# A change to a kernel

A Trainium2 kernel in raw Bass. Each change is traced through the code before it is run; then its result is given, and at the end why.

## The inputs

The reference program's inputs, by name, type and shape:

~~~text
x: float32 [1250, 512]
src: int32 [40000]
dst: int32 [40000]
edge_weight: float32 [40000]
L0_gnn_W_self: float32 [512, 512]
L0_gnn_W_neigh: float32 [512, 512]
L0_gnn_bias: float32 [512]
L0_gnn_gamma: float32 [512]
L0_gnn_beta: float32 [512]
L0_mix_Wq: float32 [512, 512]
L0_mix_bq: float32 [512]
L0_mix_Wk: float32 [512, 512]
L0_mix_bk: float32 [512]
L0_mix_Wv: float32 [512, 512]
L0_mix_bv: float32 [512]
L0_mix_Wo: float32 [512, 512]
L0_mix_bo: float32 [512]
L0_mix_W1: float32 [512, 256]
L0_mix_b1: float32 [256]
L0_mix_W2: float32 [256, 512]
L0_mix_b2: float32 [512]
L0_mix_g1: float32 [512]
L0_mix_be1: float32 [512]
L0_mix_g2: float32 [512]
L0_mix_be2: float32 [512]
L0_ffn_Wg: float32 [512, 16]
L0_ffn_bg: float32 [16]
L0_ffn_We: float32 [16, 512, 512]
L0_ffn_be: float32 [16, 512]
L1_gnn_W_conv: float32 [512, 128]
L1_gnn_b_conv: float32 [128]
L1_gnn_W_lin: float32 [128, 512]
L1_gnn_b_lin: float32 [512]
L1_mix_Wq: float32 [512, 512]
L1_mix_bq: float32 [512]
L1_mix_Wk: float32 [512, 512]
L1_mix_bk: float32 [512]
L1_mix_Wv: float32 [512, 512]
L1_mix_bv: float32 [512]
L1_mix_Wo: float32 [512, 512]
L1_mix_bo: float32 [512]
L1_mix_temperature: float32 [1]
L1_ffn_ln_g: float32 [512]
L1_ffn_ln_b: float32 [512]
L1_ffn_w_r: float32 [8, 512]
L1_ffn_b_r: float32 [8]
L1_ffn_W1: float32 [8, 512, 2048]
L1_ffn_b1: float32 [8, 2048]
L1_ffn_W2: float32 [8, 2048, 512]
L1_ffn_b2: float32 [8, 512]
~~~

## The kernel

This version passes the check below. Parts that the changes do not touch are left out, as marked.

~~~python
import math
from contextlib import ExitStack, contextmanager
import concourse.bass as bass
from concourse import mybir
ALU = mybir.AluOpType
ACT = mybir.ActivationFunctionType
F32 = mybir.dt.float32
F32R = mybir.dt.float32r
I32 = mybir.dt.int32
U32 = mybir.dt.uint32
BF16 = mybir.dt.bfloat16
AX_X = mybir.AxisListType.X
P = 128
D = 512
KD = D // P
NODES = 1250
NT = 125
T = NODES // NT
# ... lines 19 to 23 left out
BUCKET = 32
NB = -(-NODES // BUCKET)
# ... lines 26 to 28 left out
CHUNKS = GROUP // P
SLOTS_PER_P = NG * CHUNKS
ONE_HOT = T * BUCKET
DST = NB * BUCKET
SECTION = 40
# ... lines 34 to 36 left out
BANK = SECTION // BANKS
EXPERTS_0 = 16
EXPERTS = 8
DFF = 2048
GCN = 128
# ... lines 42 to 45 left out
        self.before, self.done, self.round, self.per_round = 0, 0, None, 0
# ... lines 47 to 55 left out
    def link(self, instruction):
        self.step(instruction)
        self.settle()
    @contextmanager
    def rounds(self, n, per_round):
        self.before, self.done = self.before + self.done, 0
# ... lines 62 to 65 left out
        self.before, self.done, self.round = self.before + n * per_round, 0, None
def staggered(steps, per_round, first, second, third, n=T, ways=2):
# ... lines 68 to 96 left out
def tile(a, t):
    return a[0:NT, t, :] if isinstance(t, int) else a[0:NT, bass.ds(t, 1), :].squeeze(1)
def column(a, t):
    return a[0:NT, t:t + 1] if isinstance(t, int) else a[0:NT, bass.ds(t, 1)]
# ... lines 101 to 104 left out
class Memory:
# ... lines 106 to 109 left out
    def sb(self, name, shape, dtype=F32):
        return self.stack.enter_context(self.nc.sbuf_tensor(self.prefix + name, shape, dtype))
    def psum(self, name, shape, dtype=F32):
        return self.stack.enter_context(self.nc.psum_tensor(self.prefix + name, shape, dtype))
# ... lines 114 to 123 left out
class Norm:
    def __init__(self, m, name):
        self.stats = m.sb(name + "_stats", [P, T, 6])
        self.mean, self.diff, self.var, self.std, self.rstd = (
            m.sb(f"{name}_{n}", [P, T]) for n in ("mean", "diff", "var", "std", "rstd"))
# ... lines 129 to 138 left out
    def variance(self, nc, steps, t=None):
        v = nc.vector
        mean, diff, var, std, rstd = (a[0:NT, :] if t is None else column(a, t)
# ... lines 142 to 164 left out
class Positions:
# ... lines 166 to 172 left out
        for buffer in (work[:].rearrange("p u d -> p (u d)"), work2[:].rearrange("p u d -> p (u d)"),
                       turned[:].rearrange("p u k n -> p (u k n)")):
# ... lines 175 to 180 left out
        self.before, self.ones = m.sb("before_h", [P, P], BF16), m.sb("ones_h", [P, P], BF16)
# ... lines 182 to 186 left out
        self.groups, self.groups_i, self.first, self.last = (
            m.sb("groups", [NB, 1]), m.sb("groups_i", [NB, 1], I32), m.sb("first", [NB, 1]), m.sb("last", [NB, 1]))
# ... lines 189 to 196 left out
    def section(self, a, n, j):
        at = n * SECTION + j * BANK
# ... lines 199 to 259 left out
    def bases(self, nc, dve, c, g):
# ... lines 261 to 274 left out
        v.tensor_tensor(self.base_h[:, 0, :], self.base, self.base_h[:, 1, :], ALU.subtract).then_inc(s["base_made"], 1)
# ... lines 276 to 278 left out
        v.tensor_copy(g.group_offset[0:1, :], self.table).then_inc(s["taken"], 2)
# ... lines 280 to 285 left out
    def ranks(self, nc, dve, c, g):
        s, v, r = self.s, nc.vector, slice(0, NT)
        for n in range(SECTIONS):
            at = slice(n * SECTION, (n + 1) * SECTION)
# ... lines 290 to 295 left out
            v.reduce_sum(rank.rearrange("p (j e) -> p j e", j=BANKS), self.chosen[r].rearrange("p j b e -> p j e b"),
                         AX_X).then_inc(s["taken"], 1)
            dve.wait_ge(s["taken"], n + 3)
# ... lines 299 to 305 left out
    def count(self, pe, g):
# ... lines 307 to 317 left out
        for n in range(SECTIONS):
            pe.wait_ge(s["taken"], n + 1 if n > 1 else 2)
# ... lines 320 to 327 left out
        self.x, self.xn = None, m.sb("xn_rows", [P, T, D])
        self.ones, self.ident = m.sb("ones", [P, P]), m.sb("ident", [P, P])
        self.before, self.iota = m.sb("before", [P, P]), m.sb("iota", [P, ONE_HOT])
# ... lines 331 to 344 left out
def load_matrix(sp, buffer, matrix, arrived):
    sp.dma_start(buffer[:], matrix.rearrange("(k p) n -> p k n", p=P)).then_inc(arrived, 16)
def load_row(sp, buffer, vector, arrived):
    sp.dma_start(buffer[:], vector.partition_broadcast(P)).then_inc(arrived, 16)
class Cut:
    def __init__(self, arena):
        self.arena, self.used = arena, 0
    def take(self, *shape):
        size = math.prod(shape)
        part = self.arena[:, self.used:self.used + size]
# ... lines 355 to 358 left out
            return part.rearrange("p (a b) -> p a b", a=shape[0])
        return part.rearrange("p (a b c) -> p a b c", a=shape[0], b=shape[1])
# ... lines 361 to 366 stand in the diff
        work, work2, wo, w1, w2, mixed_w = (cut.take(*shape) for shape in (
            (2, D), (2, D), (KD, D), (KD, 2 * P), (2, D), (KD, D)))
        kv_t, k_sum, q_sum, b2 = cut.take(KD, P), cut.take(D), cut.take(D), cut.take(D)
        assert cut.used <= 2 * T * DST
        w = {n: m.sb(n, [P, KD, D]) for n in ("Wq", "Wk", "Wv")}
        w["Wo"] = wo
        rows = {n: m.sb(n, [P, D]) for n in ("bq", "bk", "bv", "be1")}
        rows["b2"] = b2
        after = Cut(arena[:, 2 * T * DST + T * D:])
# ... lines 376 to 378 left out
        turned = m.sb("turned", [P, 2, KD, NT])
# ... lines 380 to 383 left out
        n1, n2, n3 = Norm(m, "n1"), Norm(m, "n2"), Norm(m, "n3")
        banks = m.psum("banks", [P, 8, D])
        ps_t = banks[:, 0:2, :]
# ... lines 387 to 400 left out
        def _(sp):
            positions.load(sp, A, g)
            for n in ("Wq", "Wk", "Wv"):
# ... lines 404 to 409 stand in the diff
            sp.dma_start(b1[:], A["L0_mix_b1"].rearrange("(k p) -> p k", p=P), allow_slow_non_contiguous=True).then_inc(s["weights"], 16)
            sp.wait_ge(positions.s["made"], 9)
            sp.dma_start(g.slot_rows.rearrange("(n p) d -> p n d", p=P),
# ... lines 413 to 419 stand in the diff
            sp.wait_ge(s["q_out"], T + 1)
            load_matrix(sp, w["Wq"], A["L0_gnn_W_neigh"], s["late_weights"])
            load_matrix(sp, w["Wk"], A["L0_gnn_W_self"], s["late_weights"])
            load_row(sp, rows["bq"], A["L0_gnn_bias"], s["late_weights"])
# ... lines 424 to 434 left out
        def _(dve):
# ... lines 436 to 443 left out
            n1.all_stats(nc, c, g.x)
            n1.variance(nc, c)
            with c.rounds(T // 2, 2) as j:
                for u in range(2):
                    t = j * 2 + u
                    c.step(n1.apply(nc, tile(g.xn, t), tile(g.x, t), t))
# ... lines 450 to 456 stand in the diff
                c.link(v.tensor_tensor(work[r, u, :], work[r, u, :], rows["g1"][r, :], ALU.mult))
                v.tensor_tensor(work[r, u, :], work[r, u, :], rows["be1"][r, :], ALU.add).then_inc(s["in_ready"], 1)
            def add_biases(t, u):
# ... lines 460 to 465 stand in the diff
            def dots(sink_to, source_to):
# ... lines 467 to 523 left out
            def attended(t, u):
                dve.wait_ge(s["d_done"], t + 3)
                c.link(v.tensor_tensor(work2[r, u, :], out(ps_b), rows["bo"][r, :], ALU.add))
                v.tensor_tensor(tile(v_, t), work2[r, u, :], tile(g.xn, t), ALU.add).then_inc(s["d_out"], 1)
# ... lines 528 to 537 left out
                c.link(v.tensor_tensor(work2[r, u, :], tile(v_, t), rows["b2"][r, :], ALU.add))
# ... lines 539 to 546 left out
        def _(act):
# ... lines 548 to 550 left out
            def copy_turned(done, ready, used, t, u):
                act.wait_ge(done, t + 3)
                act.wait_ge(used, t + 1)
                nc.scalar.copy(turned[:, u].rearrange("p k n -> p (k n)"), ps_t[:, u, 0:KD * NT]).then_inc(ready, 1)
            def evacuate(t, u):
                copy_turned(s["turned_out"], s["turned_ready"], s["v_done"], t, u)
# ... lines 557 to 562 left out
            def side(t):
# ... lines 564 to 566 left out
                nc.scalar.copy(turned[:, u].rearrange("p k n -> p (k n)"), ps_t[:, u, 0:KD * NT]).then_inc(s["side_ready"], 1)
                if t >= 2:
                    act.wait_ge(s[f"side_stored{u}"], 32 * (t // 2))
                for i, ps in enumerate((ps_a, ps_b)):
                    act.wait_ge(s["side_done"], 2 * t + i + 1)
                    nc.scalar.copy(side_out[0:NT, 2 * u + i, :], ps[0:NT, :]).then_inc(s["side_copied"], 1)
# ... lines 573 to 577 left out
            for i in range(KD):
                act.wait_ge(s["mix_done"], i + 1)
                nc.scalar.copy(mixed_w[:, i, :], (ps_b, ps_c)[i % 2]).then_inc(s["mix_out"], 1)
# ... lines 581 to 584 left out
            def gelu(t, u):
                act.wait_ge(s["h_done"], t + 3)
                act.wait_ge(s["f_done"], t + 1)
                nc.scalar.activation(hidden[:, u, 0, :], ps_a[:, 0:NT], ACT.Gelu, bias=b1[:, 0:1]).then_inc(s["h_ready"], 1)
                nc.scalar.activation(hidden[:, u, 1, :], ps_b[:, 0:NT], ACT.Gelu, bias=b1[:, 1:2]).then_inc(s["h_ready"], 1)
# ... lines 590 to 593 left out
        def _(pe):
            for n in ("turned_out", "v_done", "scaled_used", "w_used", "d_turned", "d_done", "f_turned", "h_done", "f_done"):
                pe.sem_inc(s[n], 2)
            pe.sem_inc(s["q_out"], 1)
            pe.sem_inc(s["k_out"], 1)
            pe.sem_inc(s["v_out"], 1)
            pe.sem_inc(s["d_out"], 1)
# ... lines 601 to 607 stand in the diff
                def f(t, u):
                    pe.wait_ge(ready, t + 1)
                    for i in range(KD):
                        last = pe.transpose(ps_t[:, u, i * NT:(i + 1) * NT], source[0:NT, u, i * P:(i + 1) * P],
# ... lines 612 to 653 left out
            def add_scaled(t, u):
# ... lines 655 to 658 left out
                if is_tile(t, T - 1):
                    pe.wait_ge(s["scaled_used"], T + 2)
                    pe.sem_inc(s["sums2_done"], 1)
# ... lines 662 to 665 left out
            def products(t, u):
# ... lines 667 to 673 left out
                if is_tile(t, T - 1):
                    pe.wait_ge(s["w_used"], T + 2)
                    pe.sem_inc(s["kv_done"], 1)
# ... lines 677 to 690 left out
            def ff_up(t, u):
                pe.wait_ge(s["f_ready"], t + 1)
                pe.wait_ge(s["h_ready"], t * 2 + 2)
# ... lines 694 to 698 left out
            def ff_down(t, u):
                pe.wait_ge(s["h_ready"], t * 2 + 4)
# ... lines 701 to 703 left out
                last.then_inc(s["f_done"], 1)
            staggered(b, 0, turn(s["f_in"], s["f_turned"], work), ff_up, ff_down)
# ... lines 706 to 712 stand in the diff
        m = Memory(nc, stack, "ad_")
        edges = m.sb("edges", [P, SLOTS_PER_P, 4])
        to = m.sb("to", [P, BUFS, CHUNKS, ONE_HOT], F32R)
        row, row_high, row_low = (m.sb(n, [P, BUFS, CHUNKS, P], F32R) for n in ("row", "row_high", "row_low"))
        ps = m.psum("ps", [P, BUFS, 2, 512])
        ps_w, ps_c = ps[:, :, 0, :], ps[:, :, 1, :]
        totals = arena[:, 0:2 * T * DST].rearrange("p (m b n) -> p m b n", m=2, b=T)
        weights = totals[:, 0]
        loaded, columns_made, rows_made, scaled, low_scaled, used, added, chain, arrived = (m.sem(n) for n in (
# ... lines 722 to 732 left out
        @block.sync
        def _(sp):
# ... lines 735 to 741 stand in the diff
            def build_rows(t, u):
                pool.wait_ge(used, t + 1)
                for c in range(pool_rows(t)):
                    last = nc.gpsimd.tensor_scalar(row[:, u, c, :], g.iota[:, 0:P], field(t, c, 0), None, ALU.is_equal)
                last.then_inc(rows_made, 1)
            def scale_low(t, u):
                pool.wait_ge(columns_made, t + 1)
                nc.gpsimd.tensor_tensor(row_low[:, u, CHUNKS - POOL_LOW:], row[:, u, CHUNKS - POOL_LOW:].bitcast(F32),
# ... lines 750 to 752 left out
        def _(dve):
# ... lines 754 to 762 left out
            def add(t, u):
                at = dve.value_load(g.group_offset[0:1, t:t + 1] if isinstance(t, int)
# ... lines 765 to 777 left out
        def _(act):
            act.wait_ge(loaded, 16)
            def scale(t, u):
                act.wait_ge(rows_made, t + 1)
# ... lines 782 to 789 left out
        def _(pe):
            pe.sem_inc(used, BUFS)
            pe.sem_inc(added, BUFS)
            def product(t, u):
                pe.wait_ge(columns_made, t + 1)
                pe.wait_ge(added, t + 1)
                pe.wait_ge(rows_made, t + 1)
# ... lines 797 to 806 left out
FT = DFF // P
FC = DFF // D
HALF = KD * DFF
class Experts:
    def __init__(self, nc, A, stack, arena):
        m = Memory(nc, stack, "ex_")
        self.up, self.down = A["L1_ffn_W1"], A["L1_ffn_W2"]
# ... lines 814 to 819 stand in the diff
        up, down = (w[e] if isinstance(e, int) else w[bass.ds(e, 1)].squeeze(0) for w in (self.up, self.down))
        at = 2 * u * HALF
        sp.dma_start(self.weights[:, at:at + HALF].rearrange("p (k f) -> p k f", k=KD),
                     up.rearrange("(k p) f -> p k f", p=P)).then_inc(self.loaded[u, "up"], 16)
        sp.dma_start(self.weights[:, at + HALF:at + 2 * HALF].rearrange("p (f d) -> p f d", f=FT),
# ... lines 825 to 829 left out
    for constant in (3.0, 12.0, 768.0):
# ... lines 831 to 834 left out
class Scalars:
    def __init__(self, m, name):
        self.stats, self.both = m.sb(name + "_stats", [P, 2, 6]), m.sb(name + "_both", [P, T, 2])
        self.value, self.y, self.off = (m.sb(f"{name}_{n}", [P, 2]) for n in ("value", "y", "off"))
        self.half_i = m.sb(name + "_half_i", [P, 2], I32)
        self.roots, self.lift = m.sb(name + "_roots", [P, T, 2]), m.sb(name + "_lift", [P, T])
    def mean(self, t):
        return self.both[0:NT, t, 0:1]
    def rstd(self, t):
        return self.roots[0:NT, t, 0:1]
    def second(self, t):
        return self.roots[0:NT, t, 1:2]
# ... lines 847 to 849 left out
    def one_root(self, v, c, t):
        value, y, off, half_i = (a[0:NT, 0:1] for a in (self.value, self.y, self.off, self.half_i))
        c.link(v.tensor_scalar(value, self.both[0:NT, t, 1:2], LN_EPS, None, ALU.add))
# ... lines 853 to 860 stand in the diff
        self.one_root(v, c, t)
    def take_twice(self, v, c, x, t):
        self.moments(v, c, x, t)
        c.step(v.tensor_scalar(self.value[0:NT, 0:1], self.both[0:NT, t, 1:2], LN_EPS, None, ALU.add))
# ... lines 865 to 871 stand in the diff
MID = HALF_T * NT
TURNS = ([("gate_w", 0)] + [("gate", t) for t in range(T)] + [("b1", 0)] + [("ln", t) for t in range(T)]
         + [("agg", t) for t in range(T)] + [("value", 0), ("value", 1), ("value", 2)]
         + [turn for t in range(T) for turn in ((("value", t + 3), ("row", t)) if t + 3 < T else (("row", t),))])
TURN = {key: n for n, key in enumerate(TURNS)}
def scatter_rows(nc, g, choices):
    for i in choices:
        n, t = divmod(i, T)
# ... lines 880 to 885 stand in the diff
        def at(first, *shape):
            size = math.prod(shape)
            part = arena[:, first:first + size]
            if len(shape) == 2:
# ... lines 890 to 901 stand in the diff
        agg_t = sums[:, T * GCN:T * GCN + T * NT].rearrange("p (t n) -> p t n", t=T)
        past = sums[:, 800:800 + SLOT_TILES * EXPERTS].rearrange("p (s e) -> p s e", e=EXPERTS)
        marks = sums[:, 2 * DST - T * P:].rearrange("p (t n) -> p t n", t=T)
        before_tile = sums[:, 1100:1100 + (T + 1) * EXPERTS].rearrange("p (t e) -> p t e", e=EXPERTS)
# ... lines 906 to 917 stand in the diff
        b_conv, temperature = m.sb("b_conv", [P, 1]), m.sb("temperature", [P, 1])
        small = [m.sb(f"small{i}", [P, T, HEADS]) for i in range(8)]
        qk, q_sum, k_sum, sink, alloc, comp, scale, tmp = small
# ... lines 921 to 925 left out
        in_tiles, ends, first_slot = (m.sb(n, [P, EXPERTS]) for n in ("in_tiles", "ends", "first_slot"))
# ... lines 927 to 935 stand in the diff
                 "logits_done picked counted odds_in odds2_ready slots_ready marked first_turned "
# ... lines 937 to 940 left out
        def turn_bank(key):
            return banks[:, 4 + TURN[key] % 2, :]
        def y_bank(t):
            return banks[0:NT, (0, 7)[t % 2], :]
# ... lines 945 to 954 stand in the diff
            load_row(sp, temperature, A["L1_mix_temperature"], s["tail_in"])
            sp.dma_start(b_conv[:], A["L1_gnn_b_conv"].rearrange("(p a) -> p a", a=1)).then_inc(s["tail_in"], 16)
            sp.wait_ge(s["product_done"], T)
            for buffer, name in ((wq, "Wq"), (wk, "Wk"), (wv, "Wv")):
                load_matrix(sp, buffer, A["L1_mix_" + name], s["qkv_in"])
            load_matrix(sp, w_conv, A["L1_gnn_W_conv"], s["qkv_in"])
            for buffer, name in ((bq, "mix_bq"), (bk, "mix_bk"), (bv, "mix_bv"), (b_lin, "gnn_b_lin"), (bo, "mix_bo")):
                load_row(sp, buffer, A["L1_" + name], s["qkv_in"])
            sp.dma_start(w_lin, A["L1_gnn_W_lin"]).then_inc(s["qkv_in"], 16)
            sp.wait_ge(s["chosen"], 1)
            e = sp.value_load(best[0:1, 0:1], min_val=0, max_val=EXPERTS_0 - 1)
# ... lines 966 to 973 stand in the diff
            sp.wait_ge(s["out_done"], T)
            x.load(sp, 1, 1)
            sp.wait_ge(s["tail_in"], 16 * 5)
        @block.gpsimd
        def _(pool):
            total = in_sum[r, 0, MID:]
            for b in range(1, T):
                if b > 1:
# ... lines 982 to 990 stand in the diff
                    pool.wait_ge(s["weight_summed"], b - 1)
                nc.gpsimd.tensor_tensor(total, total if b > 1 else weights[r, 0, :], weights[r, b, :],
                                        ALU.add).then_inc(s["weight_summed"], 1)
            pool.wait_ge(s["row_ready"], 1)
            for t in range(T):
                pool.wait_ge(s["ln_ready"], t + 1)
                nc.gpsimd.tensor_tensor(tile(g.x, t), tile(g.x, t), normed[r, t % 2, :], ALU.add).then_inc(s["pooled"], 1)
                pool.wait_ge(s["pooled"], 2 * t + 1)
                nc.gpsimd.tensor_tensor(tile(g.x, t), tile(g.x, t), b_lin[r], ALU.add).then_inc(s["pooled"], 1)
# ... lines 1000 to 1002 left out
        def _(act):
            def evacuate(key, to, bank):
                n = TURN[key]
                act.wait_ge(s["turned_out"], n + 1)
                nc.scalar.copy(to, bank).then_inc(s["moved_out"], 1)
            evacuate(("gate_w", 0), gate_t, turn_bank(("gate_w", 0))[:, 0:KD * EXPERTS_0].rearrange("p (k e) -> p k e", k=KD))
            def ec_normal(t):
                act.wait_ge(s["ec_ready"], t + 1)
                if t >= 2:
                    act.wait_ge(s["turned_out"], TURN["gate", t - 2] + 1)
                nc.scalar.activation(normed[r, t % 2, :], tile(g.x, t), ACT.Identity, bias=column(n1.lift, t),
                                     scale=n1.rstd(t)).then_inc(s["ec_normed"], 1)
# ... lines 1015 to 1034 left out
            def agg_out(t):
                act.wait_ge(s["agg_done"], t + 1)
                if t >= 2:
                    act.wait_ge(s["turned_out"], TURN["agg", t - 2] + 1)
                nc.scalar.activation(agg[r, t % 2, :], banks[r, 1 + t % 3, 0:GCN], ACT.Copy,
                                     scale=column(g.dinv, t)).then_inc(s["agg_out"], 1)
            for t in range(T):
                agg_out(t)
                if t:
                    evacuate(("agg", t - 1), agg_t[:, t - 1, :], turn_bank(("agg", t - 1))[:, 0:NT])
            evacuate(("agg", T - 1), agg_t[:, T - 1, :], turn_bank(("agg", T - 1))[:, 0:NT])
            def value_out(t):
                if t >= 2:
                    act.wait_ge(s["out_done"], t - 1)
                evacuate(("value", t), turned[:, t % 2, :], turn_bank(("value", t))[:, 0:KD * NT])
# ... lines 1050 to 1060 stand in the diff
                lift(t)
                if t + 3 < T:
                    value_out(t + 3)
                row_out(t)
# ... lines 1065 to 1071 stand in the diff
            c = Steps(dve, s["chain"])
            v.reduce_sum(in_sum[r, 0, 0:MID], counts[r, :, 0:MID].rearrange("p b n -> p n b"), AX_X).then_inc(s["summed"], 1)
            def degrees_in(i):
                part = in_degree[r, i * HALF_T:(i + 1) * HALF_T]
                dve.wait_ge(s["degrees"], i + 1)
# ... lines 1077 to 1083 stand in the diff
                v.scalar_tensor_tensor(tile(g.x, t), banks[r, t % 3, :], column(in_degree, t), tile(g.x, t),
                                       ALU.mult, ALU.add).then_inc(s["taken"], 1)
# ... lines 1086 to 1092 stand in the diff
            def inverse_root():
                dve.wait_ge(s["weight_degrees"], 1)
                c.link(v.tensor_scalar(positive[r, :], banks[r, 6, 0:T], 0.0, None, ALU.is_gt))
                c.link(v.tensor_tensor(degree[r, :], banks[r, 6, 0:T], positive[r, :], ALU.mult))
                c.link(v.tensor_tensor(degree[r, :], degree[r, :], positive[r, :], ALU.subtract))
# ... lines 1098 to 1110 left out
            v.tensor_scalar(spread, g.ones[er, :], logit[:, 0:1], None, ALU.mult).then_inc(s["logits"], 1)
# ... lines 1112 to 1115 left out
            v.tensor_scalar(shifted[:], scores, top0[:, 0:1], None, ALU.subtract).then_inc(s["shifted_ready"], 1)
# ... lines 1117 to 1120 left out
            dve.wait_ge(s["tail_in"], 16 * 5)
            c.link(v.reciprocal(temperature[:], temperature[:]))
            dve.wait_ge(s["qkv_in"], 16 * 10)
# ... lines 1124 to 1126 left out
            v.tensor_tensor(b_lin, b_lin, banks[:, 6, :], ALU.add).then_inc(s["row_ready"], 1)
            dve.wait_ge(s["row_ready"], 1)
            dve.wait_ge(s["fetched"], 32)
            def after_expert(t):
# ... lines 1131 to 1135 left out
                if t >= 2:
                    dve.wait_ge(s["turned_out"], TURN["ln", t - 2] + 1)
                    dve.wait_ge(s["pooled"], 2 * t - 3)
                v.tensor_scalar(normed[r, t % 2, :], tile(g.x, t), n1.mean(t), n1.rstd(t), ALU.subtract,
                                ALU.mult).then_inc(s["ln_ready"], 1)
            def add_biases(t):
                for name, bank, bias, to in (("q", 1, bq, qw[r, t % 2, :]), ("k", 2, bk, kw[r, t % 2, :]),
                                             ("v", 3, bv, tile(g.xn, t))):
                    dve.wait_ge(s[name + "_done"], t + 1)
                    v.tensor_tensor(to, banks[r, bank, :], bias[r], ALU.add).then_inc(s[name + "_out"], 1)
                dve.wait_ge(s["conv_done"], t + 1)
                v.tensor_scalar(conv[r, t, :], banks[r, 6, 0:GCN], column(g.dinv, t), None, ALU.mult).then_inc(s["conv_out"], 1)
# ... lines 1148 to 1174 left out
            v.tensor_tensor(comp[r], comp[r], comp[r], ALU.subtract).then_inc(s["comp_in"], 1)
# ... lines 1176 to 1181 left out
            def value(t):
                if t >= 2:
                    dve.wait_ge(s["turned_out"], TURN["value", t - 2] + 1)
                v.tensor_tensor(heads(scaled[r, t % 2, :]), heads(tile(g.xn, t)), over_head(tile(scale, t)),
                                ALU.mult).then_inc(s["value_ready"], 1)
            def out(t):
                dve.wait_ge(s["out_done"], t + 1)
                dve.wait_ge(s["pooled"], 2 * t + 2)
                v.tensor_tensor(tile(g.x, t), tile(g.x, t), y_bank(t), ALU.add).then_inc(s["out_taken"], 1)
                dve.wait_ge(s["out_taken"], t + 1)
# ... lines 1192 to 1201 stand in the diff
            for t in range(T):
                out(t)
                if t + 3 < T:
                    value(t + 3)
# ... lines 1206 to 1220 left out
            v.tensor_tensor(odds[r, :], top[1][r, :], top[0][r, :], ALU.subtract).then_inc(s["odds_in"], 1)
# ... lines 1222 to 1241 left out
            for t in range(T):
                v.tensor_scalar(marks[r, t, :], g.iota[r, 0:P], column(least, t), None, ALU.is_equal).then_inc(s["marked"], 1)
# ... lines 1244 to 1269 left out
        def _(pe):
            def ring(key):
                n = TURN[key]
                if n >= 2:
                    pe.wait_ge(s["moved_out"], n - 1)
                return turn_bank(key)
            def arrived(key):
                pe.wait_ge(s["moved_out"], TURN[key] + 1)
            def turn_tile(key, rows):
# ... lines 1279 to 1281 left out
                last.then_inc(s["turned_out"], 1)
            def degrees(n, bank, tiles, done):
# ... lines 1284 to 1287 left out
            def product(t):
                if t >= 3:
                    pe.wait_ge(s["taken"], t - 2)
# ... lines 1291 to 1293 left out
                last.then_inc(s["product_done"], 1)
# ... lines 1295 to 1304 left out
            for t in range(T):
                product(t)
                if t == 1:
                    pe.wait_ge(s["summed"], 1)
                    degrees(0, 6, range(HALF_T), s["degrees"])
# ... lines 1310 to 1316 stand in the diff
                                            g.ident[0:EXPERTS_0, 0:EXPERTS_0])
                    last.then_inc(s["turned_out"], 1)
                if t == 6:
                    pe.wait_ge(s["weight_summed"], T - 1)
                    degrees(1, 6, range(T), s["weight_degrees"])
# ... lines 1322 to 1332 left out
            pe.wait_ge(s["tail_in"], 16 * 5)
            pe.transpose(ring(("b1", 0))[:, 0:P], b1_rows, g.ident[:]).then_inc(s["turned_out"], 1)
            pe.wait_ge(s["qkv_in"], 16 * 10)
            pe.wait_ge(s["spread_ready"], 1)
            pe.matmul(banks[:, 6, :], conv_spread, w_lin, start=True, stop=True).then_inc(s["row_done"], 1)
# ... lines 1338 to 1374 left out
            def gather_turn(t):
                pe.wait_ge(s["agg_out"], t + 1)
                pe.transpose(ring(("agg", t))[:, 0:NT], agg[r, t % 2, :], g.ident[r, r]).then_inc(s["turned_out"], 1)
# ... lines 1378 to 1385 left out
                turn_tile(("value", t), scaled[r, t % 2, :])
# ... lines 1387 to 1400 left out
            pe.wait_ge(s["rest_in"], 48)
# ... lines 1402 to 1406 left out
            for t in range(T):
# ... lines 1408 to 1411 left out
                pe.wait_ge(s["rows_made"], t + 1)
                turn_tile(("row", t), tile(g.xn, t))
# ... lines 1414 to 1419 left out
            pe.matmul(banks[r, 2, 0:half_n], g.before[r, r], picked, start=True, stop=True).then_inc(s["counted"], 1)
            pe.matmul(banks[:, 2, half_n:2 * half_n], g.ones[r, :], picked, start=True, stop=True).then_inc(s["counted"], 1)
# ... lines 1422 to 1428 left out
def expert_tiles(nc, A, g, x):
    with ExitStack() as stack:
        m = Memory(nc, stack, "et_")
        turned, hidden_t = x.turned, m.sb("hidden_t", [P, FT, P])
        rows_in, y = m.sb("rows_in", [P, D]), m.sb("y", [P, D])
        b2, marks = m.sb("b2", [P, EXPERTS, D]), m.sb("marks", [P, T, P])
        turned_marks = hidden_t[:].rearrange("p f n -> p (f n)")[:, 0:T * NT]
        ps_t, ps_y = m.psum("ps_t", [P, D]), m.psum("ps_y", [P, D])
# ... lines 1437 to 1456 left out
        def _(sp):
# ... lines 1458 to 1465 left out
            for t in range(T):
                sp.wait_ge(s["summed"], t + 1)
# ... lines 1468 to 1470 left out
        def _(pool):
            def announce(e):
                for part in ("up", "down"):
                    pool.wait_ge(x.loaded[e % 2, part], 16 * (e // 2 + 1))
                    pool.sem_inc(s["weights_ready"], 1)
# ... lines 1476 to 1483 left out
            pool.sem_inc(s["low_done"], 1)
# ... lines 1485 to 1489 left out
            for t in range(T):
# ... lines 1491 to 1494 left out
                nc.gpsimd.tensor_tensor(g.x[0:NT, t, :], g.x[0:NT, t, :], g.xn[0:NT, t, :], ALU.add).then_inc(s["low_added"], 1)
            pool.wait_ge(s["low_added"], T)
            pool.wait_ge(s["y_stored"], last_end(pool) * 16)
            pool.sem_inc(s["all_done"], 1)
# ... lines 1499 to 1503 left out
            for t in range(T):
                pool.wait_ge(g.gathered[t], 16)
                nc.gpsimd.tensor_scalar(g.xn[0:NT, t, :], g.xn[0:NT, t, :], g.gates[0:NT, 1, t:t + 1], None,
                                        ALU.mult).then_inc(s["high_scaled"], 1)
                pool.wait_ge(s["high_scaled"], t + 1)
                nc.gpsimd.tensor_tensor(g.x[0:NT, t, :], g.x[0:NT, t, :], g.xn[0:NT, t, :], ALU.add).then_inc(s["high_added"], 1)
            pool.wait_ge(s["high_added"], T)
        @block.vector
# ... lines 1512 to 1518 stand in the diff
                                        ALU.is_equal, ALU.mult).then_inc(s["marked"], 1)
            dve.wait_ge(s["b2_in"], 16)
            with used_tiles(dve) as t:
# ... lines 1522 to 1525 left out
                nc.vector.tensor_tensor(y[:], ps_y[:], b2[:, bass.ds(e, 1), :].squeeze(1), ALU.add).then_inc(s["y_out"], 1)
            for t in range(T):
                dve.wait_ge(s["high_added"], t + 1)
                dve.wait_ge(s["last_done"], t + 1)
                nc.vector.tensor_tensor(g.x[0:NT, t, :], g.x[0:NT, t, :], ps_last[0:NT, t % 4, :], ALU.add).then_inc(s["summed"], 1)
            dve.wait_ge(s["summed"], T)
        @block.scalar
        def _(act):
            def load_rows(t):
                act.dma_start(rows_in[:], in_rows[bass.ds(t, 1)].squeeze(0)).then_inc(s["rows_loaded"], 16)
# ... lines 1536 to 1550 left out
            for n, first in enumerate(range(0, T, KD)):
                act.wait_ge(s["marks_turned"], n + 1)
                size = min(KD, T - first) * NT
                nc.scalar.copy(turned_marks[:, first * NT:first * NT + size], mark_bank(n)[:, 0:size]).then_inc(s["marks_ready"], 1)
            act.wait_ge(s["y_stored"], last_end(act) * 16)
            act.sem_inc(s["finished"], 1)
            act.wait_ge(s["rows_loaded"], last_end(act) * 16 + 16)
            act.sem_inc(s["finished"], 1)
            act.wait_ge(s["finished"], 2)
        @block.tensor
        def _(pe):
            pe.sem_inc(s["hidden_ready"], 2)
            pe.sem_inc(s["tiles_done"], 1)
# ... lines 1564 to 1568 left out
            for n, amount in (("rows_loaded", 16), ("rows_turned", 1), ("rows_ready", 1)):
                pe.sem_inc(s[n], amount)
            with used_tiles(pe) as t:
                e = entry(pe, x.expert_of, t, EXPERTS - 1)
                buffer = entry(pe, x.buffer_of, t, 1)
                pe.wait_ge(s["rows_ready"], t + 1)
                pe.wait_ge(s["weights_ready"], e * 2 + 1)
                for u in range(2):
                    with pe.If(buffer == u):
                        for f in range(FC):
                            pe.wait_ge(s["hidden_ready"], t * FC + (f + 1))
                            for i in range(KD):
                                for k in range(KD):
                                    at = 2 * u * HALF + k * DFF + (f * KD + i) * P
# ... lines 1583 to 1597 left out
            pe.wait_ge(s["rows_ready"], last_end(pe) + 1)
# ... lines 1599 to 1603 left out
            for t in range(T):
                pe.wait_ge(s["marks_ready"], t // KD + 1)
                if t >= 4:
                    pe.wait_ge(s["summed"], t - 3)
                pe.matmul(ps_last[0:NT, t % 4, :], turned_marks[:, t * NT:(t + 1) * NT], y[:], start=True,
                          stop=True).then_inc(s["last_done"], 1)
def program(nc, A):
    with ExitStack() as stack:
        g = Shared(nc, stack)
        arena = Memory(nc, stack).sb("arena", [P, 2 * 2 * HALF])
        weights, counts = (arena[:, i * T * DST:(i + 1) * T * DST].rearrange("p (t n) -> p t n", t=T) for i in range(2))
        rows = arena[:, 2 * T * DST:2 * T * DST + T * D].rearrange("p (t d) -> p t d", t=T)
        g.x = rows
# ... lines 1617 to 1623 stand in the diff
def kernel(**inputs):
    import numpy as _np
# ... lines 1626 to 1629 left out
    arrays, A = {}, {}
# ... lines 1631 to 1636 left out
        A[name] = nc.dram_tensor(name, a.shape, _mybir.dt.from_np(a.dtype), kind="ExternalInput").ap()
# ... lines 1638 to 1641 left out
~~~

## The check

Each version is built for the chip and then run in the instruction-level simulator with its race detector on. The run must end, and the outputs must be finite and agree with the reference within bounds. A version can fail by a data race, a semaphore race, a deadlock, NaN or inf, wrong values, a read of memory that it has not written, or a refusal by the build. The simulator fills memory that was never written with NaN and refuses most reads of bytes that still belong to an earlier tile.

## Change 1, to the kernel above

~~~diff
--- before.py
+++ after.py
@@ -361,6 +361,7 @@
 def flow_attention(nc, A, g, arena):
     with ExitStack() as stack:
         m = Memory(nc, stack, "fa_")
+        beta = m.sb("beta", [P, D])
         cut = Cut(arena)
         qkv = cut.take(3, T, D)
         q, k, v_ = (qkv[:, i] for i in range(3))
@@ -404,6 +405,7 @@
                 load_matrix(sp, w[n], A["L0_mix_" + n], s["weights"])
             for n in ("g1", "be1", "bq", "bk", "bv", "g2", "be2", "bo", "b2"):
                 load_row(sp, rows[n], A["L0_mix_" + n], s["weights"])
+            load_row(sp, beta, A["L0_gnn_beta"], s["weights"])
             load_matrix(sp, w["Wo"], A["L0_mix_Wo"], s["weights"])
             load_matrix(sp, w1, A["L0_mix_W1"], s["weights"])
             load_matrix(sp, w2, A["L0_mix_W2"], s["weights"])
@@ -413,7 +415,7 @@
                          positions.zeros[:].unsqueeze(1).broadcast_to([P, g.slot_tiles, D])).then_inc(positions.s["zeroed"], 16)
             sp.dma_start(g.slot_out.rearrange("(n p) d -> p n d", p=P),
                          positions.zeros[:].unsqueeze(1).broadcast_to([P, SLOT_TILES + 1, D])).then_inc(positions.s["zeroed"], 16)
-            sp.wait_ge(s["weights"], 16 * 16)
+            sp.wait_ge(s["weights"], 16 * 17)
             sp.wait_ge(positions.s["zeroed"], 32)
             sp.wait_ge(g.x_loaded, 16)
             sp.wait_ge(s["v_done"], T + 2)
@@ -450,7 +452,7 @@
             c.settle()
             n2.all_stats(nc, c, g.xn)
             n2.variance(nc, c)
-            dve.wait_ge(s["weights"], 16 * 16)
+            dve.wait_ge(s["weights"], 16 * 17)
             def prepare(t, u):
                 dve.wait_ge(s["turned_out"], t + 1)
                 c.link(n2.apply(nc, work[r, u, :], tile(g.xn, t), t))
@@ -460,6 +462,7 @@
                 for name, ps, to in (("q", ps_a, q), ("k", ps_b, k), ("v", ps_c, v_)):
                     dve.wait_ge(s[name + "_done"], t + (3 if name == "v" else 1))
                     v.tensor_tensor(tile(to, t), out(ps), rows["b" + name][r, :], ALU.add).then_inc(s[name + "_out"], 1)
+            c.link(v.tensor_tensor(b2, b2, beta[:], ALU.add))
             staggered(c, 4, prepare, add_biases, nothing)
             def softened(ps, to):
                 c.step(v.tensor_scalar(to[:], ps, FLOW_EPS, None, ALU.add))
@@ -601,7 +604,7 @@
             pe.sem_inc(s["f_out"], 1)
             pe.sem_inc(s["h_ready"], 2)
             positions.count(pe, g)
-            pe.wait_ge(s["weights"], 16 * 16)
+            pe.wait_ge(s["weights"], 16 * 17)
             b = Steps(pe, s["allocated"])
             ones = g.ones[0:NT, :]
             def turn(ready, done, source):
@@ -706,7 +709,7 @@
             pe.wait_ge(s["h_ready"], T * 2 + 2)
             for t in range(SIDE[1], T):
                 side(t)
-def adjacency(nc, g, arena):
+def adjacency(nc, A, g, x, arena):
     BUFS = 4
     POOL_LOW = 1
     with ExitStack() as stack:
@@ -735,7 +738,11 @@
             sp.dma_start(edges[:], g.sorted_edges.rearrange("(p s) f -> p s f", p=P)).then_inc(loaded, 16)
             sp.wait_ge(loaded, 16)
             sp.dma_start(g.xn[0:NT], g.neighbour.rearrange("(t p) d -> p t d", p=NT)).then_inc(arrived, 16)
-            sp.wait_ge(arrived, 16)
+            late = 2 * T * DST + T * D
+            load_row(sp, arena[:, late:late + D], A["L0_gnn_gamma"], arrived)
+            sp.dma_start(arena[0:EXPERTS_0, late + 2 * D:late + 3 * D], A["L0_ffn_Wg"]).then_inc(arrived, 16)
+            sp.dma_start(x.gate_b[:], A["L0_ffn_bg"].rearrange("(e a) -> e a", a=1)).then_inc(arrived, 16)
+            sp.wait_ge(arrived, 64)
         @block.gpsimd
         def _(pool):
             pool.wait_ge(loaded, 16)
@@ -814,6 +821,8 @@
         self.weights = arena
         self.b1, self.turned = m.sb("b1", [P, EXPERTS * FT]), m.sb("turned", [P, KD, P])
         self.ends, self.low_end = m.sb("ends", [P, EXPERTS], I32), m.sb("low_end", [P, 1], I32)
+        self.gate_b = m.sb("gate_b", [EXPERTS_0, 1])
+        self.ln_g, self.ln_b = m.sb("ln_g", [P, KD]), m.sb("ln_b", [P, KD])
         self.expert_of, self.buffer_of = m.sb("expert_of", [P, SLOT_TILES], I32), m.sb("buffer_of", [P, SLOT_TILES], I32)
         self.loaded = {(u, part): m.sem(f"loaded{u}_{part}") for u in range(2) for part in ("up", "down")}
     def load(self, sp, e, u):
@@ -853,8 +862,8 @@
         c.link(v.tensor_scalar(half_i, value.bitcast(I32), 1, None, ALU.logical_shift_right))
         c.link(v.tensor_scalar(y.bitcast(I32), half_i, -1.0, ROOT_SEED, ALU.mult, ALU.add))
         for constant in (3.0, 12.0, 768.0):
-            c.link(v.scalar_tensor_tensor(off, y, value, y, ALU.mult, ALU.mult))
-            c.link(v.scalar_tensor_tensor(y, off, -constant, y, ALU.add, ALU.mult))
+            c.link(v.tensor_scalar(off, y, value, y, ALU.mult, ALU.mult))
+            c.link(v.tensor_scalar(y, off, -constant, y, ALU.add, ALU.mult))
         c.link(v.tensor_scalar(self.rstd(t), y, -1.0 / 8192, None, ALU.mult))
     def take(self, v, c, x, t):
         self.moments(v, c, x, t)
@@ -865,7 +874,7 @@
         c.link(v.tensor_scalar(self.value[0:NT, 1:2], self.both[0:NT, t, 1:2], 1.0 + LN_EPS, LN_EPS * LN_EPS, ALU.mult, ALU.add))
         inverse_square_root(v, c, self.roots[0:NT, t, :], self.value[0:NT, :], self.half_i[0:NT, :], self.y[0:NT, :], self.off[0:NT, :])
     def lifted(self, v, t):
-        return v.scalar_tensor_tensor(column(self.lift, t), self.mean(t), -1.0, self.rstd(t), ALU.mult, ALU.mult)
+        return v.tensor_scalar(column(self.lift, t), self.mean(t), -1.0, self.rstd(t), ALU.mult, ALU.mult)
 A_LAG = 4
 EARLY = 7
 HALF_T = T // 2
@@ -880,6 +889,10 @@
         nc.gpsimd.indirect_dma_start(
             g.slot_rows, bass.IndirectOffsetOnAxis(ap=g.slots[0:NT, n, t:t + 1], axis=0),
             g.xn[0:NT, t, :], None).then_inc(g.rows_scattered, 16)
+def turned_in(nc, out, turned, x):
+    for k in range(KD):
+        last = nc.scalar.activation(out[:, k, :], turned[:, k, :], ACT.Identity, bias=x.ln_b[:, k:k + 1], scale=x.ln_g[:, k:k + 1])
+    return last
 def nodes(nc, A, g, x, arena, weights, counts, h):
     with ExitStack() as stack:
         m = Memory(nc, stack, "no_")
@@ -890,12 +903,12 @@
                 return part.rearrange("p (a b) -> p a b", a=shape[0])
             return part
         late = 2 * T * DST + T * D
-        expert, gamma, beta = at(late, KD, D), at(late, D), at(late + D, D)
+        expert, gamma = at(late, KD, D), at(late, D)
         gate_w, gate_t = at(late + 2 * D, D), at(late + 3 * D, KD, EXPERTS_0)
         early = T * DST
         wq, wk, wv, wo = (at(early + i * KD * D, KD, D) for i in range(4))
         w_conv, w_lin = at(early + 16 * D, KD, GCN), at(early + 17 * D, D)
-        bq, bk, bv, b_lin, bo, ln_g, ln_b = (at(early + (18 + i) * D, D) for i in range(7))
+        bq, bk, bv, b_lin, bo = (at(early + (18 + i) * D, D) for i in range(5))
         sums = m.sb("sums", [P, 2 * DST])
         in_sum = sums[:].rearrange("p (m n) -> p m n", m=2)
         conv = sums[:, 0:T * GCN].rearrange("p (t n) -> p t n", t=T)
@@ -906,12 +919,12 @@
         normed, turned = m.sb("normed", [P, 2, D]), m.sb("turned", [P, 2, KD * NT])
         qw, kw, both = m.sb("qw", [P, 2, D]), m.sb("kw", [P, 2, D]), m.sb("both", [P, D])
         scaled, turned_row, b1_rows, conv_spread = kw, qw, both[:, 0:P], both[:, P:2 * P]
-        agg = m.sb("agg", [P, 2, GCN])
+        agg = normed[:, 0, 0:2 * GCN].rearrange("p (u n) -> p u n", u=2)
         be = x.turned[:].rearrange("p k n -> p (k n)")
         in_degree, degree, positive, guess, root_y, root_off = (
             m.sb(n, [P, T]) for n in ("in_degree", "degree", "positive", "guess", "root_y", "root_off"))
         half_i = m.sb("half_i", [P, T], I32)
-        gate_b, logit = m.sb("gate_b", [EXPERTS_0, 1]), m.sb("logit", [EXPERTS_0, 1])
+        gate_b, logit = x.gate_b, m.sb("logit", [EXPERTS_0, 1])
         spread = qw[0:EXPERTS_0, 0, 0:P]
         shifted, odds0 = m.sb("shifted", [P, EXPERTS_0]), m.sb("odds0", [P, EXPERTS_0])
         top0, total, best = m.sb("top0", [P, 8]), m.sb("total", [P, 1]), m.sb("best", [P, 8], U32)
@@ -927,9 +940,9 @@
         spare, last_tile = sums[:, 1200:1200 + 2 * T].rearrange("p (n t) -> p n t", n=2), total
         in_tiles_i, tile_expert = m.sb("in_tiles_i", [P, EXPERTS], I32), m.sb("tile_expert", [P, SLOT_TILES])
         n1 = Scalars(m, "n1")
-        whole = m.sb("whole", [P, T])
+        whole, shift = m.sb("whole", [P, T]), m.sb("shift", [P, T])
         banks = m.psum("banks", [P, 8, D])
-        names = ("rows_in own_in qkv_in rest_in tail_in moved half_summed weight_summed summed degrees weight_degrees product_done taken "
+        names = ("own_in qkv_in rest_in tail_in half_summed weight_summed summed degrees weight_degrees product_done taken "
                  "ec_ready ec_normed turned_out moved_out gate_done logits scored shifted_ready chosen fetched odds_ready gate_ready "
                  "spread_ready row_done row_ready y_done y_taken ln_ready pooled q_done k_done v_done conv_done q_out k_out v_out conv_out "
                  "q_ready k_ready dotted comp_in comp_ready agg_done agg_out value_ready out_done out_taken h_ready lifted rows_made "
@@ -945,10 +958,6 @@
         @block.sync
         def _(sp):
             sp.dma_start(g.x[0:NT], g.own.rearrange("(t p) d -> p t d", p=NT)).then_inc(s["own_in"], 16)
-            load_row(sp, gamma, A["L0_gnn_gamma"], s["rows_in"])
-            load_row(sp, beta, A["L0_gnn_beta"], s["rows_in"])
-            sp.dma_start(gate_w[0:EXPERTS_0], A["L0_ffn_Wg"]).then_inc(s["rows_in"], 16)
-            sp.dma_start(gate_b[:], A["L0_ffn_bg"].rearrange("(e a) -> e a", a=1)).then_inc(s["rows_in"], 16)
             sp.dma_start(b1_rows, A["L1_ffn_b1"].rearrange("e (f p) -> (e f) p", p=P)).then_inc(s["tail_in"], 16)
             load_matrix(sp, router, A["L1_ffn_w_r"], s["tail_in"])
             load_row(sp, router_b, A["L1_ffn_b_r"], s["tail_in"])
@@ -966,8 +975,9 @@
             sp.dma_start(expert, A["L0_ffn_We"][bass.ds(e, 1)].squeeze(0).rearrange("(k p) n -> p k n", p=P)).then_inc(s["fetched"], 16)
             sp.dma_start(be, A["L0_ffn_be"][bass.ds(e, 1)].squeeze(0).partition_broadcast(P)).then_inc(s["fetched"], 16)
             load_matrix(sp, wo, A["L1_mix_Wo"], s["rest_in"])
-            load_row(sp, ln_g, A["L1_ffn_ln_g"], s["rest_in"])
-            load_row(sp, ln_b, A["L1_ffn_ln_b"], s["rest_in"])
+            for buffer, name in ((x.ln_g, "ln_g"), (x.ln_b, "ln_b")):
+                sp.dma_start(buffer[:], A["L1_ffn_" + name].rearrange("(k p) -> p k", p=P),
+                             allow_slow_non_contiguous=True).then_inc(s["rest_in"], 16)
             sp.wait_ge(s["agg_done"], T)
             x.load(sp, 0, 0)
             sp.wait_ge(s["rows_made"], T)
@@ -982,9 +992,6 @@
                     pool.wait_ge(s["half_summed"], b - 1)
                 nc.gpsimd.tensor_tensor(total, total if b > 1 else counts[r, 0, MID:], counts[r, b, MID:],
                                         ALU.add).then_inc(s["half_summed"], 1)
-            pool.wait_ge(s["rows_in"], 64)
-            for t in range(T):
-                nc.gpsimd.tensor_tensor(tile(h, t), tile(h, t), beta[r], ALU.add).then_inc(s["moved"], 1)
             total = in_sum[r, 1, :]
             for b in range(1, T):
                 if b > 1:
@@ -1050,11 +1057,16 @@
             def row_out(t):
                 if t >= 2:
                     act.wait_ge(s["logits_done"], t - 1)
-                evacuate(("row", t), turned_row[:, t % 2, 0:KD * NT], turn_bank(("row", t))[:, 0:KD * NT])
+                act.wait_ge(s["turned_out"], TURN["row", t] + 1)
+                turned_in(nc, turned_row[:, t % 2, 0:KD * NT].rearrange("p (k n) -> p k n", k=KD),
+                          turn_bank(("row", t))[:, 0:KD * NT].rearrange("p (k n) -> p k n", k=KD), x).then_inc(s["moved_out"], 1)
             def lift(t):
                 act.wait_ge(s["h_ready"], t + 1)
+                nc.scalar.activation(tile(g.xn, t), tile(g.x, t), ACT.Identity, bias=column(shift, t),
+                                     scale=n1.second(t)).then_inc(s["rows_made"], 1)
                 nc.scalar.activation(tile(g.x, t), tile(g.x, t), ACT.Identity, bias=column(n1.lift, t),
                                      scale=column(whole, t)).then_inc(s["lifted"], 1)
+            act.wait_ge(s["rest_in"], 48)
             for t in range(3):
                 value_out(t)
             for t in range(T):
@@ -1065,7 +1077,7 @@
             act.wait_ge(s["odds_in"], 1)
             nc.scalar.activation(odds[r, :], odds[r, :], ACT.Exp).then_inc(s["odds2_ready"], 1)
             act.wait_ge(s["first_turned"], 1)
-            nc.scalar.copy(x.turned[:].rearrange("p k n -> p (k n)"), banks[:, 3, :])
+            turned_in(nc, x.turned, banks[:, 3, :].rearrange("p (k n) -> p k n", k=KD), x)
         @block.vector
         def _(dve):
             v = nc.vector
@@ -1077,7 +1089,6 @@
                 c.link(v.tensor_scalar(part, banks[r, (6, 3)[i], i * HALF_T:(i + 1) * HALF_T], 1.0, None, ALU.max))
                 c.link(v.reciprocal(part, part))
             degrees_in(0)
-            dve.wait_ge(s["rows_in"], 64)
             dve.wait_ge(s["own_in"], 16)
             def combine(t):
                 dve.wait_ge(s["product_done"], t + 1)
@@ -1086,7 +1097,6 @@
                 dve.wait_ge(s["taken"], t + 1)
                 n1.take(v, c, tile(g.x, t), t)
                 c.link(v.scalar_tensor_tensor(tile(g.x, t), tile(g.x, t), n1.mean(t), gamma[r], ALU.subtract, ALU.mult))
-                dve.wait_ge(s["moved"], t + 1)
                 c.link(v.scalar_tensor_tensor(tile(g.x, t), tile(g.x, t), n1.rstd(t), tile(h, t), ALU.mult, ALU.add))
                 n1.take(v, c, tile(g.x, t), t)
                 n1.lifted(v, t).then_inc(s["ec_ready"], 1)
@@ -1192,10 +1202,8 @@
                 n1.take_twice(v, c, tile(g.x, t), t)
                 c.step(n1.lifted(v, t))
                 c.step(v.tensor_scalar(column(whole, t), n1.rstd(t), 1.0, None, ALU.add))
-                v.tensor_scalar(tile(g.xn, t), tile(g.x, t), n1.mean(t), n1.second(t), ALU.subtract, ALU.mult).then_inc(s["h_ready"], 1)
-                dve.wait_ge(s["h_ready"], t + 1)
-                c.link(v.tensor_tensor(tile(g.xn, t), tile(g.xn, t), ln_g[r], ALU.mult))
-                v.tensor_tensor(tile(g.xn, t), tile(g.xn, t), ln_b[r], ALU.add).then_inc(s["rows_made"], 1)
+                c.link(v.tensor_scalar(column(shift, t), n1.mean(t), -1.0, n1.second(t), ALU.mult, ALU.mult))
+                dve.sem_inc(s["h_ready"], 1)
             dve.wait_ge(s["rest_in"], 48)
             for t in range(3):
                 value(t)
@@ -1310,7 +1318,6 @@
                 if t == 2:
                     pe.wait_ge(s["half_summed"], T - 1)
                     degrees(0, 3, range(HALF_T, T), s["degrees"])
-                    pe.wait_ge(s["rows_in"], 64)
                     bank = ring(("gate_w", 0))
                     for k in range(KD):
                         last = pe.transpose(bank[:, k * EXPERTS_0:(k + 1) * EXPERTS_0], gate_w[0:EXPERTS_0, k * P:(k + 1) * P],
@@ -1512,7 +1519,10 @@
         def _(dve):
             def move_turned(t):
                 dve.wait_ge(s["rows_turned"], t + 1)
-                nc.vector.tensor_copy(turned[:].rearrange("p k n -> p (k n)"), ps_t[:]).then_inc(s["rows_ready"], 1)
+                for k in range(KD):
+                    last = nc.vector.tensor_scalar(turned[:, k, :], ps_t[:, k * P:(k + 1) * P], x.ln_g[:, k:k + 1], x.ln_b[:, k:k + 1],
+                                                   ALU.mult, ALU.add)
+                last.then_inc(s["rows_ready"], 1)
             nc.vector.memset(y[:], 0.0).then_inc(s["y_out"], 1)
             for t in range(T):
                 nc.vector.tensor_scalar(marks[0:NT, t, :], g.iota[0:NT, 0:P], g.in_last[0:NT, t:t + 1], g.gates[0:NT, 1, t:t + 1],
@@ -1617,7 +1627,7 @@
         flow_attention(nc, A, g, arena)
         with ExitStack() as layer:
             x = Experts(nc, A, layer, arena)
-            adjacency(nc, g, arena)
+            adjacency(nc, A, g, x, arena)
             g.x = Memory(nc, layer).sb("x_rows", [P, T, D])
             nodes(nc, A, g, x, arena, weights, counts, rows)
             expert_tiles(nc, A, g, x)
~~~

### Trace

1. Hunks in order.
- flow_attention: new `beta` [128, 512], one more load on `weights`, three waits raised from 256 to 272, and a linked `b2 += beta`.
- adjacency: takes `A` and `x`. Loads gamma, `Wg` and `gate_b` on `arrived`, and its wait becomes 64.
- Experts: `gate_b`, `ln_g` and `ln_b` added.
- Scalars: three `scalar_tensor_tensor` forms become `tensor_scalar`.
- New `turned_in`, scaling and shifting per partition.
- nodes: arena `beta`, `ln_g` and `ln_b` go. `agg` becomes a view of `normed[:, 0, 0:256]`. `shift` is added, and `rows_in` and `moved` go. The normalised rows are made on ScalarE, and `turned_in` replaces two copies.
- expert_tiles: `move_turned` applies ln_g and ln_b in four instructions.

2. Does 272 match? Loads on `weights` before: Wq, Wk, Wv 3; rows 9; Wo, w1, w2 3; b1 1. That is 16, and 17 with beta, so 17·16 = 272. All printed waits were raised. `b2` and `beta` have landed when VectorE passes its wait, and `c.link` settles before `staggered`.

3. Is beta still added once? The old Pool loop added it to `h` before `tile(h, t)` entered the second combine. Now `work2 = v_ + b2` carries it into the output rows. Both the `moved` wait and the loop are gone, so no waiter remains. What the side products read is in lines left out; no printed reader of the output sits between the two places.

4. Arena positions. HALF = 4·2048 = 8192, so the arena holds 32768 words. 2·T·DST = 25600, plus T·D = 5120, gives late = 30720. Gamma takes 30720–31231, gate_w 31744–32255, gate_t 32256–32319. Adjacency's `totals` ends at 25600 and `rows` at 30720, so the early loads hit neither. `arrived` collects four DMAs, 64, and sp waits for all of them inside the block. That closes the removed `rows_in` waits on Pool, VectorE and PE. The later `expert` DMA over this range still waits for `chosen`.

5. Space. flow_attention gains 2048 bytes per partition; its full total cannot be formed from the printed lines. nodes loses 1024 bytes for `agg` and gains 40 for `shift`; Experts gains tens of bytes.

6. Scalar forms. `tensor_scalar(off, y, value, y, mult, mult)` gives (y·value)·y, with two [NT, 1] fp32 pointers of one dtype. `tensor_scalar(y, off, -constant, y, add, mult)` gives (off − constant)·y. `lifted` gives −mean·rstd. The arithmetic matches the old, and each dependent one is linked.

7. Layout of ln_g: `"(k p) -> p k"` puts feature k·128+p at [p, k]. A turned row holds feature k·128+p on partition p of block k, so bias and scale as [P, 1] columns are right. Slot rows now hold unscaled rows, and `move_turned` scales every later tile while the last activation in nodes scales the first. Unused zero slots turn into ln_b, which is finite. `rest_in` is wo + ln_g + ln_b = 48, and ScalarE waits for it.

8. Does `dve.sem_inc(s["h_ready"], 1)` publish too early? A sequencer increment does not wait for the datapath. Here `lifted` and `whole` are steps on the chain and `shift` is a link, whose settle waits for the chain first, so the columns have landed.

9. ScalarE in `lift(t)` writes `g.xn` tile t and then overwrites `g.x` tile t. The second instruction writes what the first reads, with no wait between the two. VectorE's `value(t)` read the old `xn`. It incremented `value_ready`, PE turned its output, and `value_out(t)` waited for that turn before `lift(t)`: t = 0 through the initial three, t = 3 inside trip 0, t = 9 inside trip 6. Ordered. PE waits `rows_made` t+1, now met by ScalarE; no cycle arises.

10. `agg` now lies in normed slot 0: agg slot 0 is columns 0:128 and agg slot 1 columns 128:256. Who still uses normed slot 0? The last even tile is t = 8. VectorE writes it with `v.tensor_scalar(normed[r, t % 2, :] ...)`, incrementing `ln_ready` to 9. PE turns it for the q, k, v and conv products. Pool also reads it: `nc.gpsimd.tensor_tensor(tile(g.x, t), tile(g.x, t), normed[r, t % 2, :], ALU.add)`, completing at `pooled` = 2·8+1 = 17.

11. Does `agg_out(0)` follow PE's reads? It waits `agg_done` 1. The aggregation takes conv rows of all tiles, which come after the turn of ln 8 on PE, whose matmuls complete in order. So VectorE's write and PE's read are ordered.

12. Does it follow Pool's read for t = 8? `agg_out(0)` has `act.wait_ge(s["agg_done"], 1)` and, for t < 2, nothing more. VectorE's guard is `dve.wait_ge(s["pooled"], 2 * t - 3)`: t = 2 waits 1, t = 8 waits 13, t = 9 waits 15. 15 is Pool's read of tile 7; 17 would need t = 10, which never runs. The next printed VectorE wait is `2 * t + 2` in `out(t)`; `out(8)` asks 18, but `out` comes after the aggregation. q, k, v and conv come through VectorE and PE without Pool. The printed path from `ln_ready` 9 to `agg_done` 1 therefore never passes Pool's instruction for tile 8.

13. Trips of agg: t = 0 writes columns 0:128, t = 1 columns 128:256, both inside the row Pool may still read. From t = 2 the added wait is on `turned_out` for agg only. Tile 9 lies in slot 1 and is untouched. The old separate `agg` needed no such wait. By time Pool probably finishes first, yet two-input adds there are slow and it does two per tile, so no guarantee follows. Lines 1015–1034 and 1148–1174 are left out and could hold a `pooled` wait.

14. `turned_in` increments `moved_out` on its last activation only, and ScalarE finishes in queue order. `move_turned` does the same on VectorE. The turn banks keep one increment per key, so `ring` counts hold.

15. Weighing: arithmetic, counts and arena ranges hold. The one open place is the reuse of normed slot 0, where Pool's read of tile 8 and ScalarE's write of agg 0 have no printed ordering. A detector that follows semaphores would report this as a data race in nodes. The remaining doubt is a wait in the omitted lines.

Verdict before the run: it fails with a data race (chance of passing: 36 in 100).

### Result

The version failed with a data race.

~~~text
RaceCondition: Single-core race (core 0)
WRITE(no_normed) without proper synchronization with prior op READ(no_normed) which is Pool instruction #782, but this WRITE is only synchronized with Pool instructions through #780.
Prior Instruction I-7718 :  PL TensorTensor wait:S[no_ln_ready]>=9 out=[dt.float32@x_rows_set+4096:[[5120, 125], [1, 512]]] in=[dt.float32@x_rows_set+4096:[[5120, 125], [1, 512]], dt.float32@no_normed_set:[[1024, 125], [1, 512]]] op=AluOpType.add  update:S[no_pooled]++1
Current Instruction I-7875 : ACT Activation wait:S[no_agg_done]>=1 out=[dt.float32@no_normed_set:[[1024, 125], [1, 128]]] in=[dt.float32@no_banks_set+512:[[4096, 125], [1, 128]], 0, dt.float32@dinv_set:[[10, 125], [1, 1]], 0] func=ActivationFunctionType.Copy  update:S[no_agg_out]++1
~~~

## Trying a fix

Step 12 found this fault. I-7718 is Pool's tile-8 read of `no_normed`, completing at `pooled` 17; I-7875 is `agg_out(0)`, guarded only by `no_agg_done` 1. One wait for 17 before the first `agg_out` also covers `agg_out(1)`, step 13's second write into that slot.

~~~diff
--- before.py
+++ after.py
@@ -1040,4 +1040,5 @@
             nc.scalar.activation(alloc[r], alloc[r], ACT.Sigmoid).then_inc(s["comp_ready"], 1)
             nc.scalar.activation(comp[r], comp[r], ACT.Exp).then_inc(s["comp_ready"], 1)
+            act.wait_ge(s["pooled"], 2 * T - 3)
             def agg_out(t):
                 act.wait_ge(s["agg_done"], t + 1)
~~~

With T = 10 the wait asks 2·10 − 3 = 17. Pool's second add of tile 8 itself waits for 17, so no later increment can stand in for the read. Up to 17 Pool needs nothing from the aggregation, so no cycle arises, and no space is added. Slot 1 is untouched. The remaining risk is a second fault behind the first, most likely around `lift` and `h_ready`, or a left-out reader of rows whose scaling moved. Chance of passing: 84 in 100.

The patched version passed the check.

The run confirms that 17 on `pooled` orders the reported pair, and no second fault shows; the patched version was not run on a chip. The patch cures the fault with no more order than the shared slot needs. It gives up the overlap of ScalarE's first two `agg_out` writes with Pool's work up to its first add of tile 8. The change stays whole, though no run tested its other hunks alone.

## Why change 1 failed

The deciding rule, in the message and in the Trainium skill's architecture overview, is that engines run in parallel unless a semaphore orders them. A wait that brings in PE's reads of a slot does not by itself bring in Pool's reads of it. Before the change `agg` had its own buffer, so ScalarE's write and Pool's read never met and no wait between them was needed.

A chip could therefore let ScalarE overwrite tile 8's data while Pool still reads it and put wrong values in `g.x`. Not run there.

The trace in hindsight. Steps 11 and 12 decided it and hold: PE's read of tile 8 is ordered before `agg_done`, while Pool's read is not. The recount agrees: 2·9 − 3 = 15 and 2·8 + 1 = 17.

Step 13 left open whether lines 1015–1034 or 1148–1174 hold a `pooled` wait. The message settles that no wait there orders this pair. Step 3 rests on left-out lines for what the side products read, and step 5 could form no total. The patched version adds only the one wait, so the beta move, the `tensor_scalar` forms, the early loads and the space pass the check together with it. The trace named no second fault.

To carry over. When a buffer becomes a view of another, list every engine that reads or writes the old contents and find, for the last tile in that slot, what orders each such access before the new write. A ring guard that looks two tiles back does not by itself cover the accesses to the last two tiles.
